# A change to a kernel

A Trainium2 kernel in raw Bass. Each change is traced through the code before it is run; then its result is given, and at the end why.

## The inputs

From the reference program:

~~~python
kernel_name = 'mk_macaron_d2_jaxref_r8_976b86'
~~~

The reference program's inputs, by name, type and shape:

~~~text
L0_attn_x: float32 [2, 1024, 128]
L0_attn_Wi: float32 [256, 128]
L0_attn_bi: float32 [128]
L0_attn_Wf: float32 [256, 128]
L0_attn_bf: float32 [128]
L0_attn_Wg: float32 [256, 128]
L0_attn_bg: float32 [128]
L0_attn_Wo: float32 [256, 128]
L0_attn_bo: float32 [128]
L0_attn_Weg: float32 [128, 128]
L0_attn_beg: float32 [128]
L0_attn_gamma: float32 [128]
L0_attn_beta: float32 [128]
L0_ffn_Wqkv: float32 [6, 128, 3072]
L0_ffn_q_scale: float32 [6, 64]
L0_ffn_k_scale: float32 [6, 64]
L0_ffn_Wo: float32 [6, 1024, 128]
L0_ffn_ln_g: float32 [6, 128]
L0_ffn_ln_b: float32 [6, 128]
L0_ffn_W1: float32 [6, 128, 682]
L0_ffn_b1: float32 [6, 682]
L0_ffn_W2: float32 [6, 341, 128]
L0_ffn_b2: float32 [6, 128]
L1_attn_weight_qkv: float32 [128, 384]
L1_attn_out_w: float32 [128, 128]
L1_attn_out_b: float32 [128]
L1_ffn_wg1: float32 [128, 32]
L1_ffn_bg1: float32 [32]
L1_ffn_wg2: float32 [32, 40]
L1_ffn_bg2: float32 [40]
L1_ffn_We: float32 [20, 128, 128]
L1_ffn_be: float32 [20, 128]
~~~

## The kernel

This version passes the check below. Parts that the changes do not touch are left out, as marked.

~~~python
import itertools
from contextlib import ExitStack
import numpy as np
import concourse.bass as bass
from concourse import mybir
F32 = mybir.dt.float32
F16 = mybir.dt.float16
BF16 = mybir.dt.bfloat16
I32 = mybir.dt.int32
ALU = mybir.AluOpType
ACT = mybir.ActivationFunctionType
AX = mybir.AxisListType
P = 128
B, T = 2, 1024
NT = T // P
DEPTH, HEADS, DH, WIN = 6, 16, 64, 32
PAIRS = HEADS // 2
HALF = PAIRS // 2
NW = P // WIN
KEYS = 2 * WIN
# ... lines 21 to 23 left out
PAD = WIN + 1
GT = 512
NG = T // GT
# ... lines 27 to 33 left out
def rope_tables():
    half = np.arange(0, DH, 2, dtype=np.float32)
# ... lines 36 to 40 left out
    power = ((t - T // 2) / np.float32(WIN // 2)).astype(np.float32)
# ... lines 42 to 48 left out
def band_mask():
    i = (np.arange(P) % WIN)[:, None, None]
    j = np.arange(KEYS)[None, None, :]
    seen = np.broadcast_to((j >= i) & (j <= i + WIN), (P, NT, KEYS)).copy()
    seen[:WIN, 0, :WIN] = False
    return np.where(seen, 0.0, NEG).astype(np.float32)
def rsqrt_steps(dve, done, at, y, v, t, first, part=None):
    k = 0 if part != 1 else FIRST_OF_NEWTON
    def step(instruction):
        nonlocal k
        k += 1
        instruction.then_inc(done, 1)
        dve.wait_ge(done, at + k)
# ... lines 62 to 66 left out
        step(dve.scalar_tensor_tensor(out=t, in0=t, scalar=scale, in1=v, op0=ALU.mult, op1=ALU.mult))
        step(dve.scalar_tensor_tensor(out=t, in0=t, scalar=linear, in1=t, op0=ALU.add, op1=ALU.mult))
        assert k == FIRST_OF_NEWTON
    if part != 0:
        step(dve.scalar_tensor_tensor(out=y, in0=t, scalar=constant, in1=y, op0=ALU.add, op1=ALU.mult))
        step(dve.tensor_tensor(t, y, y, ALU.mult))
        step(dve.scalar_tensor_tensor(out=t, in0=t, scalar=-0.5, in1=v, op0=ALU.mult, op1=ALU.mult))
        step(dve.scalar_tensor_tensor(out=y, in0=t, scalar=1.5, in1=y, op0=ALU.add, op1=ALU.mult))
# ... lines 75 to 91 left out
    def sb(name, shape, dt=F32):
        return ctx.enter_context(nc.sbuf_tensor(name, shape, dt))
# ... lines 94 to 105 left out
def load_phase(nc, c, d, s, first):
    with ExitStack() as ctx:
        sb, ps, sem = scope(nc, ctx)
        xt = sb("xt", [P, B * NT, P])
        rows = sb("rows", [P, P])
        maskf = sb("maskf", [P, NT, KEYS])
        turned = [ps(f"ld_turned{i}", [P, 4, P]) for i in range(4)]
        turned_rows = ps("ld_turned_rows", [P, P])
        x_in, cleared, rows_in, mask_in = sem("x_in"), sem("ld_cleared"), sem("rows_in"), sem("mask_in")
        ident_done, x_turned, rows_turned, copied = sem("ident_done"), sem("x_turned"), sem("rows_turned"), sem("copied")
        single = ["L0_attn_bi", "L0_attn_bf", "L0_attn_bo", "L0_attn_bg", "L0_attn_beg", "L0_attn_gamma", "L0_attn_beta", "L1_attn_out_b"]
        c.col = {name: DEPTH * LV + i for i, name in enumerate(single)}
        with nc.Block() as block:
            @block.gpsimd
            def _(pool):
                pool.memset(c.ident[:, :], 0.0).then_inc(ident_done, 1)
                pool.memset(rows[:, :], 0.0).then_inc(cleared, 1)
# ... lines 123 to 125 left out
                pool.wait_ge(ident_done, 2)
                settle(pool, c)
                pool.tensor_copy(c.identb[:, :], c.ident[:, :]).then_inc(copied, 1)
# ... lines 129 to 135 stand in the diff
            def _(sp):
                for b in range(B):
                    sp.dma_start(xt[:, b * NT:(b + 1) * NT, :],
                                 d["L0_attn_x"][b].rearrange("(t p) f -> p t f", p=P)).then_inc(x_in, 16)
                sp.dma_start(maskf[:, :, :], d["mask"]).then_inc(mask_in, 16)
                first(sp)
            @block.scalar
            def _(act):
                act.wait_ge(cleared, 1)
                with nc.allow_non_contiguous_dma(reason="short vectors"):
                    layered = [("L0_ffn_ln_g", 0, 0, P), ("L0_ffn_ln_b", 1, 0, P), ("L0_ffn_b2", 2, 0, P)]
                    layered += [("L0_ffn_b1", 3 + i, s, w) for i, (s, w) in enumerate(FFC)]
                    layered += [("L0_ffn_b1", 6 + i, FF + s, w) for i, (s, w) in enumerate(FFC)]
                    for name, row, s, w in layered:
                        act.dma_start(rows[row:DEPTH * LV:LV, 0:w], d[name][:, s:s + w]).then_inc(rows_in, 16)
                    for name in single:
                        act.dma_start(rows[c.col[name]:c.col[name] + 1, :],
                                      d[name].rearrange("(a f) -> a f", a=1)).then_inc(rows_in, 16)
                act.wait_ge(mask_in, 16)
                act.copy(c.mask[:, :, :], maskf[:, :, :]).then_inc(copied, 1)
                act.wait_ge(x_turned, 4)
                for g in range(4):
                    b, t = g // 2, (g % 2) * 4
                    act.copy(c.X[:, b, PAD + t * P:PAD + (t + 4) * P], turned[g][:, :, :].rearrange("f t p -> f (t p)")).then_inc(copied, 1)
                act.wait_ge(rows_turned, 1)
                act.copy(c.cols[:, :], turned_rows[:, :]).then_inc(copied, 1)
            @block.tensor
            def _(pe):
# ... lines 164 to 170 left out
                pe.transpose(turned_rows[:, :], rows[:, :], c.ident[:, :]).then_inc(rows_turned, 1)
def norm_phase(nc, c, name, src, dst, affine=None, beside=None):
    NGR = B * NG
    with ExitStack() as ctx:
        sb, ps, sem = scope(nc, ctx)
# ... lines 176 to 185 left out
        place = [(g // NG, PAD + (g % NG) * GT) for g in range(NGR)]
        with nc.Block() as block:
# ... lines 188 to 190 left out
            def _(pe):
                for g, (b, s) in enumerate(place):
# ... lines 193 to 220 left out
            def _(act):
                for g, (b, s) in enumerate(place):
# ... lines 223 to 226 left out
                    else:
                        act.copy(dst[:, b, s:s + GT], back[g][:, :]).then_inc(out_done, 1)
# ... lines 229 to 238 left out
QUADS = HEADS // 4
PASSES = 2
TILES = PASSES * DEPTH * B * NT
PAIRS_IN = TILES // 2
SPAN = 4
STAGES = TILES // (2 * SPAN)
# ... lines 245 to 248 left out
RING = NW + 1
# ... lines 250 to 256 left out
def place(n):
    stage = n // (2 * SPAN)
    return stage, stage % DEPTH, n % 2, SPAN * (stage // DEPTH % 2) + n // 2 % SPAN
def pair_place(g):
    stage, layer, _, t = place(2 * g)
    return stage, layer, t
def tile_ok(n):
    return 0 <= n < TILES
# ... lines 265 to 270 left out
def from_recurrence(g):
    return pair_ok(g) and g >= PAIRS_IN // 2 and pair_place(g)[1] == 0
def counted(of, limit):
# ... lines 274 to 280 stand in the diff
TAKEN = counted(from_recurrence, PAIRS_IN)
ENDED = counted(ends_pass, PAIRS_IN)
ROWS_KEPT = counted(lambda g: pair_place(g)[2] == SPAN - 1, PAIRS_IN)
def newton_runs(n):
    return NEWTON * (n if n < TILES else TILES + (n - TILES) // 2)
def kept_of(n):
# ... lines 287 to 292 stand in the diff
def prepared_at(t):
    ended = SPAN * (DEPTH * (t // SPAN + 1) - 1) + t % SPAN + 4
    free = FIRST_ITERATION + -(-(FIRST_SLOT + (t - 1) * P) // STEPS_AN_ITERATION)
# ... lines 296 to 311 left out
class MainSemaphores:
    def __init__(self, new):
# ... lines 314 to 318 left out
        self.k_saved, self.k_fetched, self.v_saved, self.v_fetched = (
            [sem(f"{x}{b}") for b in range(B)] for x in ("k_saved", "k_fetched", "v_saved", "v_fetched"))
        self.wv_turned, self.wv_ready, self.wvo_done, self.wvo_ready = (
            sem("wv_turned"), sem("wv_ready"), sem("wvo_done"), sem("wvo_ready"))
        self.cleared = sem("cleared")
# ... lines 324 to 327 left out
        self.q_turned, self.k_turned, self.qt_ready, self.kt_ready, self.k_moved = (
            sem("q_turned"), sem("k_turned"), sem("qt_ready"), sem("kt_ready"), sem("k_moved"))
# ... lines 330 to 354 left out
def tensor_program(pe, c, s):
    bank = c.bank
    qk = [bank[:, h * 512:(h + 1) * 512] for h in range(2)]
    vp, of = bank[:, 1024:1536], bank[:, 1536:2048]
    sc = bank[:, 2048:3072]
    ge, sb = bank[:, 3072:3584], bank[:, 3584:4096]
    let_go = {"qk": None, "sc": None, "vp": None, "of": None}
    def claim(name, semaphore, count):
        if let_go[name]:
            pe.wait_ge(*let_go[name])
        let_go[name] = semaphore, count
# ... lines 366 to 373 left out
    strips = [slice(at, at + 32) for at in range(0, P, 32)]
    def recur(k):
# ... lines 376 to 379 left out
        h = (c.h[t % 2][:, :, i - 1] if i else c.h[1 - t % 2][:, :, P - 1]).unsqueeze(1)
        (at, m), (to, n) = gate_of(k), sigmoids_of(k)
# ... lines 382 to 388 left out
        for x in strips:
            last = pe.matmul(ending(ge[x, :], at, 4, m, 0), c.Wg[:, 0, 1, x], h.to_broadcast([P, m, B]), start=False, stop=True, skip_group_check=True)
        last.then_inc(s.g_done, 1)
        pe.wait_ge(s.sb_filled, filled)
        for gate in range(3):
            wide = n if gate < 2 else 1
            for x in strips:
                last = pe.matmul(ending(sb[x, :], to, 6, wide, gate), c.Wg[:, gate + 1, 1, x], h.to_broadcast([P, wide, B]), start=False, stop=True, skip_group_check=True)
        last.then_inc(s.s_done, 1)
        pe.wait_ge(s.tg_ready, k + 1)
        for x in strips:
            last = pe.matmul(ge[x, at + B:at + 2 * B], c.Weg[:, x], c.ge[:, 0, :], start=False, stop=True, skip_group_check=True)
        last.then_inc(s.e_done, 1)
    def project_q(n, h):
        if not tile_ok(n):
            return
        stage = place(n)[0]
        if h == 0:
            pe.wait_ge(s.weights_in[stage % 2], 16 * (stage // 2 + 1))
            pe.wait_ge(s.xq_ready, SHIFTS[n])
            claim("qk", s.q_prod, 2 * n + 2)
        pe.matmul(qk[h], c.xq[n % 4][:, :], c.Wqk[stage % 2][:, h * 512:(h + 1) * 512], start=True, stop=True).then_inc(s.q_done, 1)
    def project_k(n, h):
        if not tile_ok(n):
            return
        stage = place(n)[0]
        if h == 0:
            claim("qk", s.k_prod, 2 * n + 2)
        pe.matmul(qk[h], c.xq[n % 4][:, :], c.Wqk[stage % 2][:, INNER + h * 512:INNER + (h + 1) * 512], start=True, stop=True).then_inc(s.k_done, 1)
    def turn_q(n, half):
        if not tile_ok(n):
            return
        if half == 0:
            pe.wait_ge(s.q_scaled, n + 1)
            claim("sc", s.centred, 2 * n + 2)
        for k in range(half * HALF, (half + 1) * HALF):
            last = pe.transpose(sc[:, k * P:(k + 1) * P], c.t1[n % 2][:, k * P:(k + 1) * P], c.ident[:, :])
        last.then_inc(s.q_turned, 1)
    def turn_k(n, half):
        if not tile_ok(n):
            return
        if half == 0:
            pe.wait_ge(s.k_scaled, n + 1)
        pe.wait_ge(s.qt_ready, 2 * n + half + 1)
        for k in range(half * HALF, (half + 1) * HALF):
            last = pe.transpose(sc[:, k * P:(k + 1) * P], c.t1[n % 2][:, INNER + k * P:INNER + (k + 1) * P], c.ident[:, :])
        last.then_inc(s.k_turned, 1)
    def score(n, half):
# ... lines 437 to 457 stand in the diff
        if not tile_ok(n):
            return
        stage = place(n)[0]
        if stage < DEPTH:
            pe.wait_ge(s.wvo_ready, 4 * (stage + 1))
        else:
            pe.wait_ge(s.wvo_in[stage % 2], 16 * (stage // 2 - DEPTH // 2 + 1))
        claim("vp", s.v_ready, 4 * n + w + 1)
        for hq in range(4):
            last = pe.matmul(vp[WIN * hq:WIN * hq + WIN, :], c.xq[n % 4][:, WIN * w:WIN * w + WIN], c.Wvo[stage % 2][:, hq, :],
                             start=True, stop=True)
        last.then_inc(s.v_done, 1)
    def turn_probs(n, pc):
        if not tile_ok(n):
            return
        pe.wait_ge(s.p_scaled, 2 * n + pc + 1)
        claim("vp", s.pt_ready, 2 * n + pc + 1)
        for quad in range(QUADS):
            last = pe.transpose(vp[:, quad * P:(quad + 1) * P], c.probs[n % 2][:, quad, pc, :, :].rearrange("p h j -> p (h j)"),
                                c.ident[:, :])
        last.then_inc(s.p_turned, 1)
    def attend(n, pc):
        if not tile_ok(n):
            return
        _, _, b, t = place(n)
        pe.wait_ge(s.v_ready, 4 * n + 3 + pc)
        pe.wait_ge(s.pt_ready, 2 * n + 1 + pc)
        if pc == 0:
            if t == SPAN:
                pe.wait_ge(s.v_fetched[b], 16 * fetched_of(n))
            claim("of", s.x_done, n + 1)
        for quad in range(QUADS):
            for w in range(NW):
                slot = (NW * t + w - 1 + pc) % RING
                last = pe.matmul(of[WIN * w:WIN * w + WIN, 0:P], c.PT[:, pc, quad * P + WIN * w:quad * P + WIN * w + WIN],
                                 c.Vw[b][:, slot, quad * P:(quad + 1) * P],
                                 start=(pc == 0 and quad == 0), stop=(pc == 1 and quad == QUADS - 1), skip_group_check=True)
# ... lines 495 to 501 left out
    def turn_weights(stage, half):
        pe.wait_ge(s.stage_in, 32 * (stage + 1))
        if stage:
            pe.wait_ge(s.wvo_ready, 4 * stage)
        claim("vp", s.wv_ready, 2 * stage + half + 1)
        for k in range(HALF):
            pair = half * HALF + k
            last = pe.transpose(vp[:, k * P:(k + 1) * P], c.Wv[:, pair * P:(pair + 1) * P], c.ident[:, :])
        last.then_inc(s.wv_turned, 1)
# ... lines 511 to 520 stand in the diff
        stage, quarter = divmod(f, SPAN)
        if stage < 0 or stage + 1 >= DEPTH or quarter == 0:
            return
        if quarter == 1:
            turn_weights(stage + 1, half)
        else:
            join_weights(stage + 1, 2 * (quarter - 2) + half)
    def rows(g):
# ... lines 529 to 531 left out
        claim("of", s.f_taken, g + 1)
# ... lines 533 to 542 left out
    def back(g):
# ... lines 544 to 546 left out
        if feeds_recurrence(g - 1):
            pe.wait_ge(s.a_xn, 2 * FED[g - 1])
            claim("of", s.a_ready, FED[g - 1])
        else:
            claim("of", s.f_xnT, g + 1)
# ... lines 552 to 558 left out
    def project(f):
        for t in prepares(f):
# ... lines 561 to 563 left out
            claim("of", s.evacuated, 4 * (t + 1))
            claim("vp", s.evacuated, 4 * (t + 1))
            for gate in range(4):
                out = (of, vp)[gate // 2][:, gate % 2 * GCOLS:(gate % 2 + 1) * GCOLS]
                last = pe.matmul(out, c.Wg[:, gate, 0, :], c.xA[:, :, at:at + P], start=True, stop=True)
            last.then_inc(s.projected, 1)
    def y_rows(f):
# ... lines 571 to 574 left out
        at = PAD + t * P
        pe.wait_ge(s.y_added, t + 1)
        claim("vp", s.y_taken, TAKEN[g])
        for j in range(GROUP):
            last = pe.transpose(vp[:, j * P:(j + 1) * P], c.xA[:, j, at:at + P], c.ident[:, :])
        last.then_inc(s.y_rows, 1)
    def y_back(f):
# ... lines 582 to 585 left out
        claim("vp", s.y_ready, TAKEN[g])
        for j in range(GROUP):
            last = pe.transpose(vp[:, j * P:(j + 1) * P], c.yxn[:, j, :], c.ident[:, :])
        last.then_inc(s.y_flipped, 1)
    def b_rows(f):
# ... lines 591 to 593 left out
        at = PAD + pair_place(g)[2] * P
        pe.wait_ge(s.y_in_x, TAKEN[g])
        claim("vp", s.b_taken, TAKEN[g])
        for j in range(GROUP):
            last = pe.transpose(vp[:, j * P:(j + 1) * P], c.X[:, j, at:at + P], c.ident[:, :])
        last.then_inc(s.b_rows, 1)
    def b_back(f):
# ... lines 601 to 604 left out
        claim("vp", s.b_ready, TAKEN[g])
        for j in range(GROUP):
            last = pe.transpose(vp[:, j * P:(j + 1) * P], c.bxn[:, j, :], c.ident[:, :])
        last.then_inc(s.b_flipped, 1)
    def gates(g):
        if not pair_ok(g):
            return
        stage = pair_place(g)[0]
        pe.wait_ge(s.expand_in[stage % 2], 48 * (stage // 2 + 1))
        pe.wait_ge(s.f_xnT, g + 1)
        claim("of", s.f_gelu, 3 * g + 3)
        claim("vp", s.f_gelu, 3 * g + 1)
        for i, (at, w) in enumerate(FFC):
            out = (of[0:w, 0:GCOLS], of[0:w, GCOLS:], vp[0:w, 0:GCOLS])[i]
            last = pe.matmul(out, c.W1[stage % 2][:, FF + at:FF + at + w], c.fxnT[:, :], start=True, stop=True)
        last.then_inc(s.f_gate, 1)
    def lins(g):
        if not pair_ok(g):
            return
        stage = pair_place(g)[0]
        pe.wait_ge(s.f_gelu, 3 * g + 3)
        claim("of", s.f_prod, 3 * g + 3)
        claim("vp", s.f_prod, 3 * g + 1)
        for i, (at, w) in enumerate(FFC):
            out = (of[0:w, 0:GCOLS], of[0:w, GCOLS:], vp[0:w, 0:GCOLS])[i]
            last = pe.matmul(out, c.W1[stage % 2][:, at:at + w], c.fxnT[:, :], start=True, stop=True)
        last.then_inc(s.f_lin, 1)
    def contract(g):
        if not pair_ok(g):
            return
        stage = pair_place(g)[0]
        pe.wait_ge(s.f_prod, 3 * g + 3)
        claim("of", s.f_x, g + 1)
        for i, (at, w) in enumerate(FFC):
            last = pe.matmul(of[:, GCOLS:], c.W2[stage % 2][0:w, i, :], c.fg[0:w, i, :], start=(i == 0), stop=(i == 2))
        last.then_inc(s.f_out, 1)
    pe.matmul(ge, c.identb[:, :], c.mask[:, :, :].rearrange("p t k -> p (t k)"), start=True, stop=True)
    pe.matmul(sb, c.identb[:, :], c.mask[:, :, :].rearrange("p t k -> p (t k)"), start=True, stop=True).then_inc(s.opened, 1)
    step = Steps(recur)
    for f in range(LAST):
# ... lines 645 to 649 left out
        turn_probs(i - 5, 1)
# ... lines 651 to 653 left out
        turn_q(i - 3, 0)
# ... lines 655 to 659 left out
        turn_q(i - 3, 1)
# ... lines 661 to 667 left out
        rows(f - 3)
        step()
        turn_k(i - 3, 0)
        turn_k(i - 3, 1)
# ... lines 672 to 681 stand in the diff
        turn_probs(i - 4, 1)
        step()
        score(i - 3, 1)
# ... lines 685 to 692 left out
        project_k(i - 1, 1)
        turn_output(i - 4)
        b_rows(f - 1)
# ... lines 696 to 717 stand in the diff
def vector_program(dve, c, s):
    bank = c.bank
    qk, vp, of, sc = bank[:, 0:1024], bank[:, 1024:1536], bank[:, 1536:2048], bank[:, 2048:3072]
# ... lines 721 to 732 left out
    def recur(k):
# ... lines 734 to 737 left out
        sums, sigmas, rn = d[:, SUMS:SUMS + 6], d[:, SIGMAS:SIGMAS + 6], d[:, RN:RN + B]
        ig = d[:, IG:IG + 2 * B].rearrange("p (a b) -> p a b", b=B)
        def both(a):
            return a.unsqueeze(1).to_broadcast([P, 2, B])
# ... lines 742 to 764 left out
    def rotate(i, n, turned):
        stage, _, _, t = place(n)
        part = slice(i * INNER, (i + 1) * INNER)
        at = t % SPAN * DH
        table = c.rl[stage % 2]
        prod = (s.q_prod, s.k_prod)[i]
        if turned == 0:
            dve.tensor_tensor(heads(c.t1[n % 2][:, part]), heads(qk), table[:, 2 * i, at:at + DH].unsqueeze(1).to_broadcast([P, HEADS, DH]),
# ... lines 773 to 776 left out
        dve.tensor_tensor(t2[:, :].rearrange("p (h a d) -> p h a d", a=2, d=DH // 2), swapped(qk),
                          table[:, 2 * i + 1, at:at + DH].rearrange("p (a d) -> p a d", a=2).unsqueeze(1)
                          .to_broadcast([P, HEADS, 2, DH // 2]), ALU.mult).then_inc(prod, 1)
    def rotate_q(n, turned):
        if not tile_ok(n):
            return
        if turned == 0:
            stage = place(n)[0]
# ... lines 785 to 811 left out
    def norms(n, part):
# ... lines 813 to 822 left out
        if part == 0 and n:
            dve.wait_ge(s.q_scaled, min(n, TILES))
            dve.wait_ge(s.k_scaled, min(n, TILES))
        rsqrt_of(dve, s.newton, newton_runs(n), c.ssq[:, :], c.floor[:, :], c.nv[:, :], c.rnorm[:, :], c.ntmp[:, :], part)
    def largest(n):
# ... lines 828 to 832 left out
        dve.tensor_reduce(c.mx[:, :], sc.rearrange("p (h j) -> p h j", j=KEYS), AX.X, ALU.max).then_inc(s.max_done, 1)
# ... lines 834 to 863 left out
        at, to = PAD + t * P, PAD + t % SPAN * P
# ... lines 865 to 962 left out
    def finish(g):
# ... lines 964 to 967 left out
        at, of_b = PAD + t * P, PAD + t % SPAN * P
# ... lines 969 to 971 left out
        else:
            dve.wait_ge(s.col_kept, KEPT[2 * g + 1])
# ... lines 974 to 979 left out
    step = Steps(recur)
# ... lines 981 to 1044 left out
def scalar_program(act, c, s):
    bank = c.bank
    qk, vp, of, sc = bank[:, 0:1024], bank[:, 1024:1536], bank[:, 1536:2048], bank[:, 2048:3072]
    ge, sb = bank[:, 3072:3584], bank[:, 3584:4096]
    def fill(j):
# ... lines 1050 to 1052 left out
        act.copy(ge[:, INPUTS + j % 2 * 4 * AHEAD:INPUTS + (j % 2 + 1) * 4 * AHEAD],
# ... lines 1054 to 1057 left out
        at = INPUTS + k // AHEAD % 2 * 4 * AHEAD + 4 * (k % AHEAD)
# ... lines 1059 to 1065 left out
        at, to = INPUTS + j % 2 * 4 * AHEAD + 4 * r, INPUTS + j % 2 * 6 * AHEAD + 6 * r
# ... lines 1067 to 1089 left out
    def take_q(n, half):
        if not tile_ok(n):
            return
        if n:
            act.wait_ge(s.scored, n)
        act.wait_ge(s.q_turned, 2 * n + half + 1)
        act.copy(c.QT[:, half * HALF:(half + 1) * HALF, :],
                 sc[:, half * 512:(half + 1) * 512].rearrange("p (k m) -> p k m", m=P)).then_inc(s.qt_ready, 1)
    def take_k(n, half):
        if not tile_ok(n):
            return
        if n >= 2:
            act.wait_ge(s.scored, n - 1)
# ... lines 1103 to 1116 stand in the diff
        act.wait_ge(s.centred, 2 * n + 2)
        pr = c.probs[n % 2][:, :, :, :, :].rearrange("p q a h j -> p (q a h j)")
        act.activation(pr, pr, ACT.Exp).then_inc(s.exp_done, 1)
    def take_values(n, w):
        if not tile_ok(n):
            return
        _, _, b, t = place(n)
        act.wait_ge(s.v_done, 4 * n + w + 1)
        if n >= 2:
            act.wait_ge(s.pv_done, n - 1)
            if kept_of(n - 2):
                act.wait_ge(s.v_saved[b], 16 * kept_of(n - 2))
        act.copy(c.Vw[b][:, (NW * t + w) % RING, :], vp).then_inc(s.v_ready, 1)
    def take_probs(n, pc):
# ... lines 1131 to 1135 left out
        act.copy(c.PT[:, pc, :], vp).then_inc(s.pt_ready, 1)
    def take_output(n):
# ... lines 1138 to 1142 left out
        act.copy(c.at[:, :], of[:, 0:P]).then_inc(s.o_ready, 1)
    def take_weights(stage, half):
        act.wait_ge(s.wv_turned, 2 * stage + half + 1)
        if stage:
            act.wait_ge(s.wvo_done, 4 * stage)
        act.copy(c.WvT[:, half * HALF:(half + 1) * HALF, :], vp.rearrange("p (k m) -> p k m", m=P)).then_inc(s.wv_ready, 1)
    def keep_weights(stage, hq):
        act.wait_ge(s.wvo_done, 4 * stage + hq + 1)
        if stage >= 2:
            act.wait_ge(s.v_done, NW * 2 * SPAN * (stage - 1))
            act.wait_ge(s.wvo_saved, 16 * (stage - 1))
        act.copy(c.Wvo[stage % 2][:, hq, :], vp).then_inc(s.wvo_ready, 1)
    def keep_made(i, half):
        stage, quarter = divmod(i, SPAN)
        if stage < 0 or stage + 1 >= DEPTH or quarter == 0:
            return
        if quarter == 1:
            take_weights(stage + 1, half)
        else:
            keep_weights(stage + 1, 2 * (quarter - 2) + half)
    def scale(g):
# ... lines 1164 to 1173 left out
        if feeds_recurrence(g - 1):
            t = pair_place(g - 1)[2]
            at = PAD + t * P
            act.copy(c.xA[:, :, at:at + P], of[:, GCOLS:].rearrange("p (b k) -> p b k", b=B)).then_inc(s.a_ready, 1)
    def evacuate(f):
        for t in prepares(f):
# ... lines 1180 to 1184 left out
            for gate in range(4):
                k = c.col["L0_attn_b" + GATES[gate]]
                to = vs[:, (gate - 1) * B:gate * B, :] if gate else vg[:, 0:B, :]
                x = (of, vp)[gate // 2][:, gate % 2 * GCOLS:(gate % 2 + 1) * GCOLS]
                act.activation(to, x.rearrange("p (b k) -> p b k", b=B), ACT.Identity, bias=c.cols[:, k:k + 1]).then_inc(s.evacuated, 1)
    def take_rows(g):
# ... lines 1191 to 1201 left out
        act.copy(c.frow[:, 0:cols], of[:, 0:cols]).then_inc(s.f_taken, 1)
    def take_y_back(i):
# ... lines 1204 to 1211 left out
        act.activation(c.yl[:, :], vp[:, 0:GCOLS], ACT.Identity, bias=offset, scale=gain).then_inc(s.y_ready, 1)
    def take_b_rows(i):
# ... lines 1214 to 1220 left out
        act.copy(c.brow[:, :], vp[:, 0:GCOLS]).then_inc(s.b_taken, 1)
    def take_y_rows(i):
# ... lines 1223 to 1229 left out
        act.copy(c.yrow[:, :], vp[:, 0:GCOLS]).then_inc(s.y_taken, 1)
    def take_b_back(i):
# ... lines 1232 to 1234 left out
        at = PAD + pair_place(g)[2] * P
        act.wait_ge(s.b_flipped, TAKEN[g])
        act.copy(c.xA[:, :, at:at + P], vp[:, 0:GCOLS].rearrange("p (b k) -> p b k", b=B)).then_inc(s.b_ready, 1)
    def gelu(g):
# ... lines 1239 to 1244 left out
        for i in (2, 0, 1):
            w = FFC[i][1]
            gate = (of[0:w, 0:GCOLS], of[0:w, GCOLS:], vp[0:w, 0:GCOLS])[i]
# ... lines 1248 to 1255 left out
    step_g, step = Steps(recur_g), Steps(recur)
    for f in range(LAST):
# ... lines 1258 to 1270 left out
        take_q(i - 3, 0)
# ... lines 1272 to 1278 left out
        take_q(i - 3, 1)
# ... lines 1280 to 1288 left out
        take_k(i - 3, 0)
# ... lines 1290 to 1294 left out
        take_k(i - 3, 1)
# ... lines 1296 to 1321 left out
        step()
        take_q(i - 2, 0)
        scale(f - 3)
# ... lines 1325 to 1336 stand in the diff
        take_k(i - 2, 1)
        step_g()
        step()
        square_q(i)
def pool_program(pool, c, s):
# ... lines 1342 to 1344 left out
    def shift(n):
        if not tile_ok(n):
            return
        stage, layer, b, t = place(n)
        g = n // 2
        at = PAD + t * P
# ... lines 1351 to 1366 left out
        if t == SPAN - 1:
            pool.tensor_copy(c.xcol[64:P, layer, b:b + 1], c.xA[64:P, b, at + P - 1:at + P]).then_inc(s.col_kept, 1)
            pool.wait_ge(s.col_kept, KEPT[n])
    def move_k(n):
        if not tile_ok(n):
            return
        t = place(n)[3]
# ... lines 1374 to 1388 stand in the diff
        pool.wait_ge(s.q_prod, 2 * n + 2)
        t1 = c.t1[n % 2][:, 0:INNER]
        pool.tensor_tensor(t1, t1, t2[:, :], ALU.add).then_inc(s.q_sum, 1)
# ... lines 1392 to 1397 left out
    def norm_q(n):
# ... lines 1399 to 1403 left out
        pool.tensor_tensor(t1, t1, c.rnorm[:, 0:HEADS].unsqueeze(2).to_broadcast([P, HEADS, DH]),
                           ALU.mult).then_inc(s.q_scaled, 1)
    def norm_k(n):
# ... lines 1407 to 1411 left out
        pool.tensor_tensor(t1, t1, c.rnorm[:, HEADS:2 * HEADS].unsqueeze(2).to_broadcast([P, HEADS, DH]),
                           ALU.mult).then_inc(s.k_scaled, 1)
    def norm_probs(n, pc):
# ... lines 1415 to 1418 left out
        pool.tensor_tensor(pr, pr, c.rinv[n % 2][:, :].rearrange("p (q h) -> p q h", h=4).unsqueeze(3).to_broadcast([P, QUADS, 4, WIN]),
                           ALU.mult).then_inc(s.p_scaled, 1)
    def shift_rows(g):
# ... lines 1422 to 1427 left out
        at = PAD + t % SPAN * P
# ... lines 1429 to 1431 left out
        if t == SPAN:
            pool.tensor_copy(c.fx[64:P, :, 1:], c.xB[64:P, :, at:at + P - 1]).then_inc(s.fx_ready, 1)
            pool.wait_ge(s.fx_ready, done + 2)
            pool.tensor_copy(c.fx[64:P, :, 0:1], c.fcol[64:P, layer, :].unsqueeze(2)).then_inc(s.fx_ready, 1)
# ... lines 1436 to 1438 left out
        if t == SPAN - 1:
            pool.tensor_copy(c.fcol[64:P, layer, :].unsqueeze(2), c.xB[64:P, :, at + P - 1:at + P]).then_inc(s.row_kept, 1)
# ... lines 1441 to 1451 left out
        at = PAD + pair_place(g)[2] * P
        pool.wait_ge(s.y_ready, TAKEN[g])
        pool.tensor_tensor(c.X[:, :, at:at + P], c.X[:, :, at:at + P], c.yl[:, :].rearrange("p (b k) -> p b k", b=B), ALU.add).then_inc(s.y_in_x, 1)
    pool.memset(c.ssq[:, :], 1.0).then_inc(s.cleared, 1)
    pool.memset(c.floor[:, 0:2 * HEADS], 0.0).then_inc(s.cleared, 1)
    pool.memset(c.floor[:, 2 * HEADS:], 1e-5).then_inc(s.cleared, 1)
    pool.memset(c.cn[:, :, :], 0.0).then_inc(s.zeroed, 1)
    pool.memset(c.h[1][:, :, :], 0.0).then_inc(s.zeroed, 1)
    pool.wait_ge(s.cleared, 8)
    pool.wait_ge(s.zeroed, 2)
    for f in range(LAST):
# ... lines 1463 to 1477 left out
        add_k(i - 1)
        shift(i + 1)
        norm_probs(i - 3, 0)
# ... lines 1481 to 1488 stand in the diff
        for i, g in enumerate(GATES):
            for half in range(2):
                sp.dma_start(c.Wg[:, i, half, :], c.d[f"L0_attn_W{g}"][half * P:(half + 1) * P, :]).then_inc(s.r_in, 16)
        sp.dma_start(c.Weg[:, :], c.d["L0_attn_Weg"]).then_inc(s.r_in, 16)
    def save_k(stage):
# ... lines 1494 to 1512 stand in the diff
        for n in (2 * SPAN * stage + 6, 2 * SPAN * stage + 7):
            sp.wait_ge(s.v_ready, 4 * n + 4)
            if stage >= 2 * DEPTH:
                sp.wait_ge(s.v_fetched[n % 2], 16 * (stage % DEPTH + 1))
            sp.dma_start(c.v_kept[stage % DEPTH, n % 2], c.Vw[n % 2][:, (NW * SPAN - 1) % RING, :]).then_inc(s.v_saved[n % 2], 16)
    def fetch_v(stage):
        if stage < 0 or stage // DEPTH % 2 == 0:
            return
        for n in (2 * SPAN * stage, 2 * SPAN * stage + 1):
            sp.wait_ge(s.pv_done, n - 1)
            sp.wait_ge(s.v_saved[n % 2], 16 * kept_of(n - 2))
            sp.dma_start(c.Vw[n % 2][:, (NW * SPAN - 1) % RING, :], c.v_kept[stage % DEPTH, n % 2]).then_inc(s.v_fetched[n % 2], 16)
    for stage in range(STAGES + 1):
# ... lines 1526 to 1535 left out
        if 0 < stage < DEPTH:
            sp.wait_ge(s.wvo_done, 4 * stage)
            sp.dma_start(c.Wv[:, :], c.d["L0_ffn_Wqkv"][layer, :, 2 * INNER:]).then_inc(s.stage_in, 16)
            sp.dma_start(c.Wo[:, :, :], c.d["L0_ffn_Wo"][layer].rearrange("(j p) n -> p j n", p=P)).then_inc(s.stage_in, 16)
# ... lines 1540 to 1545 left out
        if here:
            if stage >= DEPTH:
                sp.wait_ge(s.v_done, NW * 2 * SPAN * (stage - 1))
                sp.wait_ge(s.wvo_saved, 16 * max(layer + 1, min(DEPTH, stage - 1)))
                sp.dma_start(c.Wvo[stage % 2][:, :, :], c.wvo_kept[layer]).then_inc(s.wvo_in[stage % 2], 16)
# ... lines 1551 to 1554 left out
        if stage < DEPTH:
            sp.wait_ge(s.wvo_ready, 4 * (stage + 1))
            sp.dma_start(c.wvo_kept[layer], c.Wvo[stage % 2][:, :, :]).then_inc(s.wvo_saved, 16)
    for i in range(2):
        sp.wait_ge(s.weights_in[i], 16 * (STAGES // 2))
        sp.wait_ge(s.tables_in[i], 16 * (STAGES // 2))
        sp.wait_ge(s.expand_in[i], 48 * (STAGES // 2))
# ... lines 1562 to 1569 stand in the diff
def weight_buffers(c, sb):
    c.Wqk = [sb(f"Wqk{i}", [P, 2 * INNER]) for i in range(2)]
    c.Wvo = [sb(f"Wvo{i}", [P, 4, QUADS * P]) for i in range(2)]
    lent = [sb(f"lent{i}", [P, INNER]) for i in range(3)]
    c.Wv, c.Wo, c.WvT = lent[0], *(a[:, :].rearrange("p (j n) -> p j n", n=P) for a in lent[1:])
# ... lines 1575 to 1581 stand in the diff
    w1, w2 = c.W1[stage % 2], c.W2[stage % 2]
    w = FFC[2][1]
    sp.dma_start(w1[:, :], c.d["L0_ffn_W1"][layer]).then_inc(s.expand_in[stage % 2], 16)
    sp.dma_start(w2[:, 0:2, :], c.d["L0_ffn_W2"][layer, 0:256, :].rearrange("(j p) n -> p j n", p=P)).then_inc(s.expand_in[stage % 2], 16)
    sp.dma_start(w2[0:w, 2, :], c.d["L0_ffn_W2"][layer, 256:FF, :]).then_inc(s.expand_in[stage % 2], 16)
def first_loads(sp, c, s, rope, qks, rope_in):
# ... lines 1588 to 1592 left out
    sp.dma_start(c.Wo[:, :, :], d["L0_ffn_Wo"][0].rearrange("(j p) n -> p j n", p=P)).then_inc(s.stage_in, 16)
    sp.dma_start(c.Wqk[0][:, :], d["L0_ffn_Wqkv"][0, :, 0:2 * INNER]).then_inc(s.weights_in[0], 16)
    expand_in(sp, c, s, 0)
def scaled_table(eng, made, rope, qks, layer, i):
    scale = qks[:, 2 * (i % 2) + i // 2, layer * DH:(layer + 1) * DH]
    return eng.tensor_tensor(made[layer][:, i, :, :], rope[:, i, :, :], scale.unsqueeze(1).to_broadcast([P, NT, DH]), ALU.mult)
def first_tables(pool, made, rope, qks, rope_in, swapped, early):
    pool.wait_ge(rope_in, 16 * 3)
    for i in range(2):
        halves = [qks[:, j, :].rearrange("p (l a d) -> p l a d", a=2, d=DH // 2) for j in (i, 2 + i)]
        for a in range(2):
            pool.tensor_copy(halves[1][:, :, a, :], halves[0][:, :, 1 - a, :]).then_inc(swapped, 1)
# ... lines 1605 to 1608 left out
def tables_phase(nc, c, s, made, rope, qks):
    with ExitStack() as ctx:
        sb, ps, sem = scope(nc, ctx)
        multiplied, stored = sem("tb_multiplied"), sem("tb_stored")
        late = [layer for layer in range(DEPTH) if layer not in EARLY_TABLES]
        turned, joined = ([ps(f"tb_{x}{i}", [P, 512]) for i in range(n)] for x, n in (("turned", 2), ("joined", 4)))
        with nc.Block() as block:
            @block.sync
            def _(sp):
                for layer in EARLY_TABLES:
                    sp.dma_start(c.tables[layer], made[layer][:, :, :, :]).then_inc(stored, 16)
                for n, layer in enumerate(late):
# ... lines 1621 to 1624 left out
            def _(pe):
                pe.wait_ge(s.stage_in, 32)
                for half in range(2):
                    for k in range(HALF):
                        pair = half * HALF + k
                        last = pe.transpose(turned[half][:, k * P:(k + 1) * P], c.Wv[:, pair * P:(pair + 1) * P], c.ident[:, :])
# ... lines 1631 to 1639 stand in the diff
            def _(act):
                for half in range(2):
                    act.wait_ge(s.wv_turned, half + 1)
                    act.copy(c.WvT[:, half * HALF:(half + 1) * HALF, :], turned[half][:, :].rearrange("p (k m) -> p k m", m=P)).then_inc(s.wv_ready, 1)
                for hq in range(4):
                    act.wait_ge(s.wvo_done, hq + 1)
                    act.copy(c.Wvo[0][:, hq, :], joined[hq][:, :]).then_inc(s.wvo_ready, 1)
            @block.vector
            def _(dve):
                for layer in late:
                    for i in range(4):
                        scaled_table(dve, made, rope, qks, layer, i).then_inc(multiplied, 1)
def main_phase(nc, c, s):
    with ExitStack() as ctx:
        sb, ps, sem = scope(nc, ctx)
# ... lines 1655 to 1664 left out
        c.QT = sb("QT", [P, PAIRS, P])
        c.probs = [sb(f"probs{i}", [P, QUADS, 2, 4, WIN]) for i in range(2)]
        c.PT = sb("PT", [P, 2, QUADS * P])
        c.at = sb("at", [P, P])
# ... lines 1669 to 1679 left out
        c.bank = ps("banks", [P, 8 * 512])
        with nc.Block() as block:
# ... lines 1682 to 1685 left out
            def _(pool):
                pool.memset(c.xB[:, :, 0:PAD], 0.0).then_inc(s.cleared, 1)
# ... lines 1688 to 1697 left out
def experts_phase(nc, c, nm):
    E, N16 = EXPERTS, B * NT
    EP = E + 8 - TOPK
    with ExitStack() as ctx:
        sb, ps, sem = scope(nc, ctx)
# ... lines 1703 to 1712 left out
        with ExitStack() as low:
# ... lines 1714 to 1719 left out
            with nc.Block() as block:
# ... lines 1721 to 1753 left out
                def _(act):
# ... lines 1755 to 1759 left out
                    for g in range(4):
                        act.wait_ge(gt_turned, g + 1)
                        act.copy(gT[:, g // 2, (g % 2) * GT:(g % 2 + 1) * GT], h_ps[g][0:E, :]).then_inc(gt_ready, 1)
                @block.vector
                def _(dve):
                    k = 0
                    def step(instruction):
                        nonlocal k
                        k += 1
                        instruction.then_inc(soft, 1)
                        dve.wait_ge(soft, k)
                    def wide(a, w=E):
                        return a.unsqueeze(2).to_broadcast([P, N16, w])
# ... lines 1773 to 1854 left out
def full_attention_phase(nc, c):
    BAND = P // 4
    with ExitStack() as ctx:
        sb, ps, sem = scope(nc, ctx)
# ... lines 1859 to 1867 left out
        bank = ps("a_banks", [P, 8 * 512])
        part = lambda i, n=1: bank[:, i * 512:(i + n) * 512]
        w_in, rounded, made, evacuated, turned_w = sem("fa_w_in"), sem("fa_rounded"), sem("fa_made"), sem("fa_evacuated"), sem("fa_turned_w")
        with nc.Block() as block:
# ... lines 1872 to 1876 left out
            def _(dve):
# ... lines 1878 to 1882 left out
                for lo in (0, P - BAND):
                    rows = slice(lo, lo + BAND)
                    dve.tensor_copy(c.xA[rows, :, PAD:PAD + T], xh[rows, :, :]).then_inc(rounded, 1)
                    dve.tensor_copy(w[rows, :], wh[rows, :]).then_inc(rounded, 1)
# ... lines 1887 to 1904 left out
            def _(act):
# ... lines 1906 to 1910 left out
                for g in range(4):
                    act.wait_ge(made, 8 + g + 1)
                    act.copy(V[:, 4 * g:4 * g + 4, :].rearrange("p n d -> p (n d)"), part(g)).then_inc(evacuated, 1)
                act.wait_ge(turned_w, 1)
                act.copy(owT[:, :], part(4)[:, 0:P]).then_inc(evacuated, 1)
# ... lines 1916 to 1920 left out
        with nc.Block() as block:
# ... lines 1922 to 2007 left out
            def _(act):
# ... lines 2009 to 2014 left out
                def rest(t, more):
                    for b in range(B):
# ... lines 2017 to 2019 left out
                        act.copy(pT[b][:, :], t_ps).then_inc(pt_ready, 1)
# ... lines 2021 to 2023 left out
                        act.copy(yT[b][:, :], y_ps[:, 0:P]).then_inc(y_ready, 1)
# ... lines 2025 to 2027 left out
        sb, ps, sem = scope(nc, ctx)
# ... lines 2029 to 2056 left out
        sb, ps, sem = scope(nc, ctx)
# ... lines 2058 to 2060 left out
        stage = 5
        c.depth = DEPTH
        c.X, c.xA = (sb(x, [P, B, PAD + T]) for x in ("X", "xA"))
        c.ident, c.identb = sb("ident", [P, P]), sb("identb", [P, P], BF16)
# ... lines 2065 to 2069 left out
        c.k_kept, c.v_kept = dram("k_kept", (DEPTH, B, P, PAIRS, WIN)), dram("v_kept", (DEPTH, B, P, QUADS * P))
        with ExitStack() as ctx2:
            sb, ps, sem = scope(nc, ctx2)
            c.mask = sb("mask", [P, NT, KEYS], BF16)
# ... lines 2074 to 2111 left out
~~~

## The check

Each version is built for the chip and then run in the instruction-level simulator with its race detector on. The run must end, and the outputs must be finite and agree with the reference within bounds. A version can fail by a data race, a semaphore race, a deadlock, NaN or inf, wrong values, a read of memory that it has not written, or a refusal by the build. The simulator fills memory that was never written with NaN and refuses most reads of bytes that still belong to an earlier tile.

## Change 1, to the kernel above

~~~diff
--- before.py
+++ after.py
@@ -129,7 +129,7 @@
                 pool.memset(c.xA[:, :, 0:PAD], 0.0).then_inc(cleared, 1)
                 pool.memset(c.ones[:, :], 1.0).then_inc(cleared, 1)
                 for buf in c.KT:
-                    pool.memset(buf[:, :, :, :], 0.0).then_inc(s.cleared, 1)
+                    pool.memset(buf[:, :, :], 0.0).then_inc(s.cleared, 1)
                 for buf in c.Vw:
                     pool.memset(buf[:, :, :], 0.0).then_inc(s.cleared, 1)
             @block.sync
@@ -274,7 +274,7 @@
     return list(itertools.accumulate(of(n) for n in range(limit)))
 SHIFTS = counted(lambda n: 3 if place(n)[3] == SPAN else 2, TILES)
 ROW_SHIFTS = counted(lambda g: 3 if pair_place(g)[2] == SPAN else 2, PAIRS_IN)
-MOVES = counted(lambda n: 0 if place(n)[3] == SPAN else 2, TILES)
+MOVES = counted(lambda n: place(n)[3] != SPAN, TILES)
 KEPT = counted(lambda n: place(n)[3] == SPAN - 1, TILES)
 FETCHED = counted(lambda n: place(n)[3] == SPAN, TILES)
 FED = counted(feeds_recurrence, PAIRS_IN)
@@ -287,6 +287,9 @@
     return (KEPT[n] + 1) // 2
 def fetched_of(n):
     return (FETCHED[n] + 1) // 2
+def head_of(quad, hq):
+    par = quad // 2
+    return slice(64 * par, 64 * par + 64), 4 * (quad % 2) + hq
 def added_at(t):
     last = (t + 1) * P - 1 + FIRST_SLOT
     return FIRST_ITERATION + last // STEPS_AN_ITERATION + (last % STEPS_AN_ITERATION >= 3)
@@ -437,21 +440,24 @@
         if not tile_ok(n):
             return
         t = place(n)[3]
-        pe.wait_ge(s.kt_ready, 4 * n + 2 * half + 2)
         if half == 0:
+            pe.wait_ge(s.kt_ready, 2 * n + 2)
             if t == SPAN:
-                pe.wait_ge(s.k_fetched[n % 2], 32 * fetched_of(n))
+                pe.wait_ge(s.k_fetched[n % 2], 16 * fetched_of(n))
             else:
                 pe.wait_ge(s.k_moved, MOVES[n])
-        for w in range(NW):
-            pe.matmul(sc[WIN * w:WIN * w + WIN, half * 512:(half + 1) * 512], c.identb[:, WIN * w:WIN * w + WIN],
-                      c.mask[:, t, :].unsqueeze(1).to_broadcast([P, 8, KEYS]), start=True, stop=False, skip_group_check=True)
+            for par in range(2):
+                for w in range(NW):
+                    pe.matmul(sc[WIN * w:WIN * w + WIN, par * 512:(par + 1) * 512], c.identb[:, WIN * w:WIN * w + WIN],
+                              c.mask[:, t, :].unsqueeze(1).to_broadcast([P, 8, KEYS]), start=True, stop=False, skip_group_check=True)
         for pair in range(half * HALF, (half + 1) * HALF):
-            for w in range(NW):
-                last = pe.matmul(sc[WIN * w:WIN * w + WIN, pair * 2 * KEYS:(pair + 1) * 2 * KEYS],
-                                 c.QT[:, pair, WIN * w:WIN * w + WIN],
-                                 c.KT[n % 2][:, pair, :, WIN * w:WIN * w + KEYS],
-                                 start=False, stop=True, skip_group_check=True)
+            for par in range(2):
+                rows, at = slice(64 * par, 64 * par + 64), par * 512 + pair * KEYS
+                for w in range(NW):
+                    last = pe.matmul(sc[WIN * w:WIN * w + WIN, at:at + KEYS],
+                                     c.QT[rows, pair, WIN * w:WIN * w + WIN],
+                                     c.KT[n % 2][rows, pair, WIN * w:WIN * w + KEYS],
+                                     start=False, stop=True, skip_group_check=True)
         if half:
             last.then_inc(s.scored, 1)
     def values(n, w):
@@ -511,10 +517,8 @@
     def join_weights(stage, hq):
         pe.wait_ge(s.wv_ready, 2 * stage + 2)
         claim("vp", s.wvo_ready, 4 * stage + hq + 1)
-        par = hq % 2
-        rows = slice(64 * par, 64 * par + 64)
         for quad in range(QUADS):
-            pair = 2 * quad + hq // 2
+            rows, pair = head_of(quad, hq)
             last = pe.matmul(vp[:, quad * P:(quad + 1) * P], c.WvT[rows, pair, :], c.Wo[rows, pair, :], start=True, stop=True)
         last.then_inc(s.wvo_done, 1)
     def make_weights(f, half):
@@ -672,10 +676,10 @@
         values(i - 4, 3)
         step()
         y_rows(f - 1)
+        turn_probs(i - 4, 0)
+        project_q(i - 1, 0)
+        step()
         score(i - 3, 0)
-        turn_probs(i - 4, 0)
-        step()
-        project_q(i - 1, 0)
         project_q(i - 1, 1)
         step()
         attend(i - 4, 0)
@@ -696,22 +700,22 @@
         step()
         values(i - 3, 2)
         turn_q(i - 2, 0)
+        turn_q(i - 2, 1)
         step()
         back(f - 3)
         values(i - 3, 3)
         turn_k(i - 2, 0)
         step()
         make_weights(f - 1, 1)
-        turn_q(i - 2, 1)
+        turn_k(i - 2, 1)
         b_back(f - 1)
         gates(f - 3)
         step()
         project_q(i, 0)
+        project_q(i, 1)
+        step()
+        lins(f - 3)
         score(i - 2, 0)
-        project_q(i, 1)
-        turn_k(i - 2, 1)
-        step()
-        lins(f - 3)
         step()
         score(i - 2, 1)
         turn_probs(i - 3, 0)
@@ -1103,14 +1107,12 @@
             if MOVES[n] > MOVES[n - 1]:
                 act.wait_ge(s.k_moved, MOVES[n])
             if kept_of(n - 2):
-                act.wait_ge(s.k_saved[n % 2], 32 * kept_of(n - 2))
+                act.wait_ge(s.k_saved[n % 2], 16 * kept_of(n - 2))
         else:
             act.wait_ge(s.k_moved, MOVES[n])
         act.wait_ge(s.k_turned, 2 * n + half + 1)
-        for par in range(2):
-            rows = slice(64 * par, 64 * par + 64)
-            act.copy(c.KT[n % 2][rows, half * HALF:(half + 1) * HALF, par, WIN:],
-                     sc[rows, half * 512:(half + 1) * 512].rearrange("p (k m) -> p k m", m=P)).then_inc(s.kt_ready, 1)
+        act.copy(c.KT[n % 2][:, half * HALF:(half + 1) * HALF, WIN:],
+                 sc[:, half * 512:(half + 1) * 512].rearrange("p (k m) -> p k m", m=P)).then_inc(s.kt_ready, 1)
     def exponent(n):
         if not tile_ok(n):
             return
@@ -1325,12 +1327,12 @@
         step_g()
         take_values(i - 3, 3)
         step()
-        take_k(i - 2, 0)
+        take_q(i - 2, 1)
         keep_made(f - 1, 1)
         take_b_back(f - 1)
-        take_q(i - 2, 1)
         step_g()
         step()
+        take_k(i - 2, 0)
         gelu(f - 3)
         step_g()
         step()
@@ -1374,15 +1376,13 @@
         if t == SPAN:
             return
         if n >= 2:
-            pool.wait_ge(s.kt_ready, 4 * (n - 1))
+            pool.wait_ge(s.kt_ready, 2 * (n - 1))
             pool.wait_ge(s.scored, n - 1)
-        for par in range(2):
-            rows = slice(64 * par, 64 * par + 64)
-            if t == 0:
-                pool.memset(c.KT[n % 2][rows, :, par, 0:WIN], 0.0).then_inc(s.k_moved, 1)
-            else:
-                pool.tensor_copy(c.KT[n % 2][rows, :, par, 0:WIN], c.KT[n % 2][rows, :, par, P:]).then_inc(s.k_moved, 1)
-            pool.wait_ge(s.k_moved, MOVES[n] - 1 + par)
+        if t == 0:
+            pool.memset(c.KT[n % 2][:, :, 0:WIN], 0.0).then_inc(s.k_moved, 1)
+        else:
+            pool.tensor_copy(c.KT[n % 2][:, :, 0:WIN], c.KT[n % 2][:, :, P:]).then_inc(s.k_moved, 1)
+        pool.wait_ge(s.k_moved, MOVES[n])
     def add_q(n):
         if not tile_ok(n):
             return
@@ -1481,8 +1481,6 @@
         move_k(i - 1)
         norm_probs(i - 3, 1)
 def sync_program(sp, c, s):
-    def halves(buf, at):
-        return [buf[64 * par:64 * par + 64, :, par, at:at + WIN] for par in range(2)]
     def load_recurrence():
         sp.wait_ge(s.wvo_done, 4 * DEPTH)
         sp.wait_ge(s.wvo_ready, 4 * DEPTH)
@@ -1494,19 +1492,17 @@
         if stage < 0 or stage // DEPTH % 2:
             return
         for n in (2 * SPAN * stage + 6, 2 * SPAN * stage + 7):
-            sp.wait_ge(s.kt_ready, 4 * n + 4)
+            sp.wait_ge(s.kt_ready, 2 * n + 2)
             if stage >= 2 * DEPTH:
-                sp.wait_ge(s.k_fetched[n % 2], 32 * (stage % DEPTH + 1))
-            for par, half in enumerate(halves(c.KT[n % 2], P)):
-                sp.dma_start(c.k_kept[stage % DEPTH, n % 2, 64 * par:64 * par + 64], half).then_inc(s.k_saved[n % 2], 16)
+                sp.wait_ge(s.k_fetched[n % 2], 16 * (stage % DEPTH + 1))
+            sp.dma_start(c.k_kept[stage % DEPTH, n % 2], c.KT[n % 2][:, :, P:]).then_inc(s.k_saved[n % 2], 16)
     def fetch_k(stage):
         if stage < 0 or stage // DEPTH % 2 == 0:
             return
         for n in (2 * SPAN * stage, 2 * SPAN * stage + 1):
             sp.wait_ge(s.scored, n - 1)
-            sp.wait_ge(s.k_saved[n % 2], 32 * kept_of(n - 2))
-            for par, half in enumerate(halves(c.KT[n % 2], 0)):
-                sp.dma_start(half, c.k_kept[stage % DEPTH, n % 2, 64 * par:64 * par + 64]).then_inc(s.k_fetched[n % 2], 16)
+            sp.wait_ge(s.k_saved[n % 2], 16 * kept_of(n - 2))
+            sp.dma_start(c.KT[n % 2][:, :, 0:WIN], c.k_kept[stage % DEPTH, n % 2]).then_inc(s.k_fetched[n % 2], 16)
     def save_v(stage):
         if stage < 0 or stage // DEPTH % 2:
             return
@@ -1562,8 +1558,8 @@
         sp.wait_ge(s.wvo_in[i], 16 * (STAGES - DEPTH) // 2)
     sp.wait_ge(s.stage_in, 32 * DEPTH)
     for b in range(B):
-        sp.wait_ge(s.k_saved[b], 16 * KEPT[-1])
-        sp.wait_ge(s.k_fetched[b], 16 * FETCHED[-1])
+        sp.wait_ge(s.k_saved[b], 8 * KEPT[-1])
+        sp.wait_ge(s.k_fetched[b], 8 * FETCHED[-1])
         sp.wait_ge(s.v_saved[b], 8 * KEPT[-1])
         sp.wait_ge(s.v_fetched[b], 8 * FETCHED[-1])
 EARLY_TABLES = (1, 2, 3)
@@ -1575,7 +1571,7 @@
     c.Wg = lent[0][:, :].rearrange("p (g a n) -> p g a n", g=4, a=2)
     c.W1 = [sb(f"W1{i}", [P, 2 * FF]) for i in range(2)]
     c.W2 = [sb(f"W2{i}", [P, 3, P]) for i in range(2)]
-    c.KT = [sb(f"KT{i}", [P, PAIRS, 2, WIN + P]) for i in range(2)]
+    c.KT = [sb(f"KT{i}", [P, PAIRS, WIN + P]) for i in range(2)]
     c.Vw = [sb(f"Vw{i}", [P, RING, QUADS * P]) for i in range(2)]
 def expand_in(sp, c, s, stage):
     layer = stage % DEPTH
@@ -1631,9 +1627,8 @@
                     last.then_inc(s.wv_turned, 1)
                 pe.wait_ge(s.wv_ready, 2)
                 for hq in range(4):
-                    rows = slice(64 * (hq % 2), 64 * (hq % 2) + 64)
                     for quad in range(QUADS):
-                        pair = 2 * quad + hq // 2
+                        rows, pair = head_of(quad, hq)
                         last = pe.matmul(joined[hq][:, quad * P:(quad + 1) * P], c.WvT[rows, pair, :], c.Wo[rows, pair, :], start=True, stop=True)
                     last.then_inc(s.wvo_done, 1)
             @block.scalar
~~~

### Trace

1. The hunks, in the diff's order.
 - load_phase: the memset of `c.KT` becomes three-dimensional.
 - `MOVES`: one increment per move instead of two.
 - `head_of(quad, hq)` is new: rows `64*(quad//2)`, pair `4*(quad%2)+hq`.
 - `score`: `kt_ready`, `k_fetched`, mask matmuls over both banks of `sc`, K=64 matmuls placed at `par*512 + pair*KEYS`.
 - `join_weights`: rows and pair now depend on the quad; target is bank `vp`.
 - PE loop: `score`, `project_q`, `turn_q`, `turn_k` reordered around `step()`.
 - `take_k`: one copy of 128 partitions, one `kt_ready`; `k_saved` by 16.
 - ACT loop: `take_q(i-2,1)` and `take_k(i-2,0)` trade places.
 - `move_k`: one instruction, one `k_moved`.
 - `save_k`/`fetch_k`: one DMA each; final waits are `8 * KEPT[-1]` and `8 * FETCHED[-1]`.
 - `c.KT` shape is `[P, PAIRS, WIN+P]`.
 - tables_phase: `head_of` feeds `joined[hq]`.

2. Shapes. KT shrinks from 8*2*160 to 8*160 fp32 per partition, so space falls. `c.KT[:, :, P:]` is columns 128..159, 32 wide. `k_kept` is (DEPTH, B, P, PAIRS, WIN), so `k_kept[layer, b]` is [128, 8, 32] and matches both DMAs. The move copies 128..159 to 0..31, which do not overlap.

3. Is the head order consistent? Scores for (par, pair) land at column 512*par + 64*pair, so head slot h' = 8*par + pair. The softmax side divides `sc` in runs of KEYS, and quad = h'//4, hq = h'%4. This gives par = quad//2 and pair = 4*(quad%2)+hq. Slot 0 is (0,0), slot 7 is (0,7) in quad 1 with hq 3, slot 15 is (1,7) in quad 3 with hq 3. `head_of(3,3)` gives rows 64..127, pair 7. Closed for the printed lines. Both stage 0 (tables_phase) and later stages (`join_weights`) use the function.

4. Does dropping the zero half change the products? Formerly K=128 met a KT half filled with zeros. Now `c.QT[rows, pair, ...]` and `c.KT[n % 2][rows, pair, ...]` both use 64 rows at start 0 or 64, and take_k copies partitions straight across. The same sum results. Start partitions 0 and 64 with output columns at 32w are row and column tile positions the Trainium skill's tensor page allows.

5. PSUM bits in `score`. With half 0, eight mask matmuls (`start=True`, 8*64 = 512 columns) clear and set all four quadrants of both banks of `sc`. Pairs 0..3 then add at 0..255 of each bank, and half 1 adds pairs 4..7 at 256..511 with no further start. Does the mask overwrite K transposes not yet taken? `pe.wait_ge(s.kt_ready, 2 * n + 2)` requires both take_k copies. For n=0 that is 2, for n=1 it is 4. Closed.

6. Row tiles in `score`. Rows 0..63 write only columns 0..511 and rows 64..127 only 512..1023, so each row tile has its own bank. Mask matmuls use all 128 rows. No two partial row tiles share a bank here.

7. Counts. `take_k` gives 2 per tile; `move_k` waits `2*(n-1)`, which is all of tile n-2. `save_k` waits 2n+2. For each b there are KEPT[-1]/2 saves of 16, giving 8*KEPT[-1]; fetches likewise. `kept_of` and `fetched_of` count per b, so 16 times is right. `MOVES[0]` is the Python value True, since `accumulate` passes the first item unchanged; True is an integer equal to 1, and later entries are integers. Where the builder takes it as an index it is 1.

8. Can the new order deadlock in the second half? PE: turn_q(0), turn_q(1), step, back, values 3, turn_k(0), step, make_weights, turn_k(1), b_back, gates, step, project_q twice, step, lins, score(0), step, score(1). ACT: take_q(0), scale, take_values 3, step, take_q(1), keep_made, take_b_back, step, take_k(0), gelu, step, take_k(1), step. turn_k(1) needs `qt_ready` 2n+2, given by take_q(1), which now stands ahead of take_b_back; so b_back behind turn_k(1) closes no cycle. lins needs gelu, which stands behind take_k(0), and turn_k(0) was issued long before. score(0) needs take_k(1), which sits behind the same step that PE has already issued. No cycle among the printed lines.

9. First half: turn_k(i-3,0) and (i-3,1) stood together already, and score(i-3,0) now comes one step later. `project_q(i-1,0)` moves ahead of a step and waits for the DVE's release of `qk`. The DVE loop order is left out, so that point cannot be decided.

10. `join_weights`. For hq=0 the old code used `par = hq % 2`, so all four quads read rows 0..63, and the next hq waited through `claim("vp", ...)` until ACT had copied the bank. New trips for hq=0: quad 0 is rows 0..63, pair 0, vp columns 0..127; quad 1 is rows 0..63, pair 4, columns 128..255; quad 2 is rows 64..127, pair 0, columns 256..383; quad 3 is rows 64..127, pair 4, columns 384..511. Quads 1 and 2 are consecutive, on different row tiles, and both write `vp`, bank 2, over partitions 0..127. Does anything stand between them? The loop body has no wait; the only increment is on the last matmul.

11. Is queue order enough? The Trainium skill's PSUM page says different row tiles may not access one bank at the same time, that software must synchronise them, and that two such writes of one tiling mode to one bank × quadrant raise the collision error even though the tensor page has matmuls of different row groups overlapping. Disjoint columns do not help, as the collision is per bank × quadrant. Matmuls start and complete in order, but their streams overlap, so order of completion does not close this.

12. tables_phase has the same pattern sooner. `joined[hq]` is [P, 512] fp32, exactly one bank. For hq=0 quads 0,1 use rows 0..63 and quads 2,3 rows 64..127 with no wait between. It runs before the main phase, for all four hq, on every schedule.

13. Weighing. Layouts, counts and the printed slot order hold. The fault met first is in tables_phase: row tiles 0 and 64 write the same bank `joined[0]` back to back, repeated in `join_weights`. Left over are the unseen DVE order of step 9 and how strictly the simulator tracks row tiles. The forecast is a PSUM bank conflict, reported as a race.

Verdict before the run: it fails with a data race (chance of passing: 40 in 100).

### Result

The version failed with a data race.

~~~text
PsumBankConflict: PSUM bank conflict (core 0): PE WRITE(tb_joined0) and the earlier PE WRITE(tb_joined0) both use PSUM bank 2, partitions 0-31, and nothing orders them: the earlier instruction is PE instruction #59 and engine PE is only synchronized with PE instructions through #57. PSUM collision: two Tensor Engine matmuls from different row tiles (stationary operands at SBUF partitions 0 and 64, tiling mode 64x128) write the same PSUM bank quadrant (partitions 0-127 and 0-127) without ordering. The PE array runs different row tiles of one tiling mode concurrently; on trn2 this is NRT error 1004 (PSUM_COLLISION) at 4 or more fp32 columns per matmul and silently wrong sums at 1-2 columns.
Prior Instruction I-362 :  PE Matmult out=[dt.float32@tb_joined0_set+128:[[512, 128], [1, 128]]] in=[dt.float32@lent1_set+512:[[1024, 64], [1, 128]], dt.float32@lent2_set+512:[[1024, 64], [1, 128]]] start_tensor_calc=True stop_tensor_calc=True tile_size=(64, 128) tile_position=(0, 0) 
Current Instruction I-363 :  PE Matmult out=[dt.float32@tb_joined0_set+256:[[512, 128], [1, 128]]] in=[dt.float32@lent1_set+65536:[[1024, 64], [1, 128]], dt.float32@lent2_set+65536:[[1024, 64], [1, 128]]] start_tensor_calc=True stop_tensor_calc=True tile_size=(64, 128) tile_position=(64, 0) 
~~~

## Trying a fix

Step 12 found this fault and step 10 its repeat in `join_weights`. Instructions I-362 and I-363 are quads 1 and 2 of hq 0: columns 128 and 256 of `tb_joined0`, bank 2, row tiles 0 and 64. Each bank must receive one row tile only.

~~~diff
--- before.py
+++ after.py
@@ -288,7 +288,10 @@
 def fetched_of(n):
     return (FETCHED[n] + 1) // 2
-def head_of(quad, hq):
-    par = quad // 2
-    return slice(64 * par, 64 * par + 64), 4 * (quad % 2) + hq
+def head_of(k, part):
+    par = part // 2
+    return slice(64 * par, 64 * par + 64), 4 * (k % 2) + 2 * (part % 2) + k // 2
+def part_of(wvo, part):
+    hq, at = 2 * (part % 2), 2 * P * (part // 2)
+    return wvo[:, hq:hq + 2, at:at + 2 * P]
 def added_at(t):
     last = (t + 1) * P - 1 + FIRST_SLOT
@@ -1154,5 +1157,5 @@
             act.wait_ge(s.v_done, NW * 2 * SPAN * (stage - 1))
             act.wait_ge(s.wvo_saved, 16 * (stage - 1))
-        act.copy(c.Wvo[stage % 2][:, hq, :], vp).then_inc(s.wvo_ready, 1)
+        act.copy(part_of(c.Wvo[stage % 2], hq), vp.rearrange("p (h n) -> p h n", h=2)).then_inc(s.wvo_ready, 1)
     def keep_made(i, half):
         stage, quarter = divmod(i, SPAN)
@@ -1639,5 +1642,5 @@
                 for hq in range(4):
                     act.wait_ge(s.wvo_done, hq + 1)
-                    act.copy(c.Wvo[0][:, hq, :], joined[hq][:, :]).then_inc(s.wvo_ready, 1)
+                    act.copy(part_of(c.Wvo[0], hq), joined[hq][:, :].rearrange("p (h n) -> p h n", h=2)).then_inc(s.wvo_ready, 1)
             @block.vector
             def _(dve):
~~~

Each group of four products now uses one row half, 0..63 for the first two groups and 64..127 for the last two. The ACT copies place 2 by 256 columns, so `Wvo` keeps its head order. Counts stay, and readers of `Wvo` already wait for all four copies. The risks are an index slip and the order of `project_q` against the left-out DVE loop, which the first fault could have hidden. Chance of passing: 80 in 100.

The patched version passed the check.

The passing run bears out that each group of four products now reads one row half and that `part_of` restores the head order. It was not run on a chip. The patch cures the fault in both places, with no added wait and no part of the change given up; only the call sites' names `quad` and `hq` mislead now. "Each bank must receive one row tile only" is too strict: `vp` receives both, separated by `claim`.

## Why change 1 failed

The Trainium skill's PSUM page gives the rule: different row tiles of one tiling mode must not write one bank quadrant without synchronisation, and disjoint columns do not help. Before the change, the rows were fixed per `hq`, so each `joined[hq]` bank met one row tile, and in `join_weights` the `claim("vp", s.wvo_ready, ...)` wait separated the `hq` rounds.

A chip would be harmed too: both the page and the message give error 1004 at 4 or more fp32 columns, and these matmuls write 128.

The trace in hindsight. The forecast before the first run was right, and steps 10 to 12 decided it. Step 8 rested partly on left-out lines (the bodies of `gelu` and the recurrence steps), and step 9 on the left-out DVE order. The patched version keeps those orders and passes, which settles both doubts for the simulator, and with them the counts of step 7 and the head order of step 3. The failing run stopped in tables_phase, so it did not show the second place, `join_weights`; the patched version has the pattern in neither place. The doubt in step 13 about whether the simulator tracks row tiles is settled: it does.

To carry over. When a change alters which contraction rows a matmul reads, list for each PSUM bank the row tiles that write it. Between writes of different row tiles of one tiling mode to one bank quadrant, the later must wait until the earlier has completed, even at disjoint columns.
